# A change to a kernel

A Trainium2 kernel in raw Bass. Each change is traced through the code before it is run; then its result is given, and at the end why.

## The inputs

From the reference program:

~~~python
kernel_name = 'mk_macaron_d2_jaxref_r8_895da4'
~~~

The reference program's inputs, by name, type and shape:

~~~text
L0_attn_x: float32 [8, 256, 128]
L0_attn_qkv_w: float32 [384, 128]
L0_attn_qkv_b: float32 [384]
L0_attn_out_w: float32 [128, 128]
L0_attn_out_b: float32 [128]
L0_attn_decay_alpha: float32 [16]
L0_ffn_wqkv: float32 [2, 128, 1536]
L0_ffn_q_scale: float32 [2, 64]
L0_ffn_k_scale: float32 [2, 64]
L0_ffn_wo: float32 [2, 512, 128]
L0_ffn_ln_g: float32 [2, 128]
L0_ffn_ln_b: float32 [2, 128]
L0_ffn_w1: float32 [2, 128, 682]
L0_ffn_b1: float32 [2, 682]
L0_ffn_w2: float32 [2, 341, 128]
L0_ffn_b2: float32 [2, 128]
L1_attn_w_qkv: float32 [128, 384]
L1_attn_b_qkv: float32 [384]
L1_attn_w_gate: float32 [128, 128]
L1_attn_b_gate: float32 [128]
L1_attn_w_proj: float32 [128, 128]
L1_attn_b_proj: float32 [128]
L1_attn_ln_g: float32 [128]
L1_attn_ln_b: float32 [128]
L1_ffn_Ws1: float32 [128, 512]
L1_ffn_bs1: float32 [512]
L1_ffn_Ws2: float32 [256, 128]
L1_ffn_bs2: float32 [128]
L1_ffn_We1: float32 [12, 128, 768]
L1_ffn_be1: float32 [12, 768]
L1_ffn_We2: float32 [12, 384, 128]
L1_ffn_be2: float32 [12, 128]
L1_ffn_Wr: float32 [128, 12]
L1_ffn_br: float32 [12]
~~~

## The kernel

This version passes the check below. Parts that the changes do not touch are left out, as marked.

~~~python
from collections import namedtuple
from contextlib import ExitStack
import concourse.bass as bass
import itertools
import numpy as np
from concourse import mybir
F32 = mybir.dt.float32
U32 = mybir.dt.uint32
F16 = mybir.dt.float16
BF16 = mybir.dt.bfloat16
ALU = mybir.AluOpType
ACT = mybir.ActivationFunctionType
# ... lines 13 to 25 left out
AH, AD, ABLK = 16, 8, 32
# ... lines 27 to 38 left out
ph_pool x_new stats_raw stats_ready p_self rs_ready ln_done ln_ps q_ps k_ps v_ps vx1 sqk_done rq_ab rk_ab
qr_ready kadd_ready vx0 ssk_raw ss_ready rn_ready kr_ready qT_ps qT_ready kT_ps kT_ready v_ready sim_ready
# ... lines 41 to 64 left out
def constants():
# ... lines 66 to 75 left out
    blk, loc = pos // ABLK, pos % ABLK - ABLK // 2
    for r in range(4):
# ... lines 78 to 81 left out
        for b in range(SEQ // ABLK):
            side = np.sign(blk - b)
            atab[(r1 == (r + 1) % 4) & (u == b), 0, r] = -(ABLK * abs(blk - b) + side * loc) * (side != 0)
            atab[(r1 == (r + 1) % 4) & (u == b), 1, r] = blk == b
            atab[(r1 == (r + 2) % 4) & (u == b), 0, r] = blk == b
            atab[(r1 == (r + 2) % 4) & (u == b), 1, r] = np.sign(b - blk) * loc
# ... lines 88 to 104 left out
def build(nc, a, out):
    with ExitStack() as ctx:
# ... lines 107 to 223 left out
        both, lg = halves(flat(pA[1]))
# ... lines 225 to 269 left out
        def phase_end(eng, me, k):
            eng.drain().then_inc(done[me], 1)
            for other in engines:
                if other != me:
                    eng.wait_ge(done[other], k)
            eng.sem_inc(s.passed, 1)
# ... lines 276 to 444 left out
        def lo_pe(pe, l, pb):
            tb, hb = pb * NT, pb * NBATCH
            def hT_of(q):
                return uT[:, q * P:(q + 1) * P]
            def k_proj(q):
                n = tb + q
                if l:
                    pe.wait_ge(s.xT_done, hb - NBATCH + q // 2 + 1)
                if n:
                    pe.wait_ge(s.rk_ab, n)
                pe.matmul(BK[:, :], hT_of(q), wqkv_l(l, 1), start=True, stop=True).then_inc(s.k_ps, 1)
            def q_proj(q):
                n = tb + q
                if n:
                    pe.wait_ge(s.rq_ab, n)
                pe.matmul(BQ[:, :], hT_of(q), wqkv_l(l, 0), start=True, stop=True).then_inc(s.q_ps, 1)
            def v_proj(q):
                n = tb + q
                if q > 1:
                    pe.wait_ge(s.x1_done, n - 1)
                elif n:
                    pe.wait_ge(s.v_ready, n)
                pe.matmul(BV[:, :], hT_of(q), wqkv_l(l, 2), start=True, stop=True).then_inc(s.v_ps, 1)
            def q_turn(q):
                n = tb + q
                pe.wait_ge(s.qr_ready, n + 1)
                if n:
                    pe.wait_ge(s.kT_ready, n)
                for w in range(4):
                    m = pe.transpose(BT[:, w * P:(w + 1) * P], qr[:, w * P:(w + 1) * P], ident[:, :])
                m.then_inc(s.qT_ps, 1)
            def k_turn(q):
                n = tb + q
                pe.wait_ge(s.kr_ready, n + 1)
                pe.wait_ge(s.qT_ready, n + 1)
                for w in range(4):
                    m = pe.transpose(BT[:, w * P:(w + 1) * P], kr[:, w * P:(w + 1) * P], ident[:, :])
                m.then_inc(s.kT_ps, 1)
            def sims(q):
                c, t = lo_geometry(q)
                n = tb + q
                pe.wait_ge(s.kT_ready, n + 1)
                if n:
                    pe.wait_ge(s.exp_done, 2 * n)
                for blk in range(2):
                    for x in range(2):
                        rows, out = slice(64 * x, 64 * x + 64), slice(64 * blk, 64 * blk + 64)
                        pe.matmul(BS[x][out, :].rearrange("p (u k) -> p u k", u=4), ident_h[rows, :],
                                  bc(band_h[rows, 2 * t + blk, :].unsqueeze(1), [64, 4, P]),
                                  start=True, stop=False, skip_group_check=True)
                for u in range(4):
                    for blk in range(2):
                        for x in range(2):
                            rows = slice(64 * x, 64 * x + 64)
                            if t == 0:
                                keys = kT[c][rows, u, 0:P]
                            elif blk == 0:
                                keys = kT[c][rows, u, 64:192].rearrange("p (a k) -> p a k", a=2)[:, ::-1, :]
                            else:
                                keys = kT[c][rows, u, P:SEQ]
                            m = pe.matmul(BS[x][64 * blk:64 * blk + 64, u * P:(u + 1) * P],
                                          qT[c][rows, u, t * P + 64 * blk:t * P + 64 * blk + 64], keys,
                                          start=False, stop=True, skip_group_check=True)
                m.then_inc(s.sim_ready, 1)
            def turn(q, x):
                n = tb + q
                pe.wait_ge(s.probs_ready, 2 * n + x + 1)
                if n or x:
                    pe.wait_ge(s.pT_ready, 2 * n + x)
                pr = probs(q, x)
                for u in range(4):
                    m = pe.transpose(BP[:, u * P:(u + 1) * P], pr[:, u * P:(u + 1) * P], ident[:, :])
                m.then_inc(s.pT_ps, 1)
            def pv(q):
                c, t = lo_geometry(q)
                n = tb + q
                pe.wait_ge(s.pT_ready, 2 * n + 2)
                if n:
                    pe.wait_ge(s.o_ready, n)
                pe.wait_ge(s.v_ready, n + 1)
                if not n:
                    pe.wait_ge(s.wt_ready, TABLES["vec"])
                if n == 2 * NT:
                    pe.wait_ge(s.uT_ready, NCH + NBATCH)
                if t:
                    pe.wait_ge((s.vx0, s.vx1)[c], 32 * (n // 4 + 1))
                for u in range(4):
                    for blk in range(1 + t):
                        for x in range(2):
                            h = 2 * u + x
                            if t == 0:
                                v, cols = vv[c][:, 0, :], slice(u * P, (u + 1) * P)
                            else:
                                v = (vx[c][:, :], vv[c][:, 1, :])[blk]
                                cols = slice(u * P + 64 * blk, u * P + 64 * blk + 64)
                            m = pe.matmul(BO[64 * x:64 * x + 64, cols], v[:, h * LD:(h + 1) * LD], pT[x][:, cols],
                                          start=True, stop=True)
                m.then_inc(s.pv_done, 1)
            def out_proj(q):
                n = tb + q
                pe.wait_ge(s.o_ready, n + 1)
                if q + 1 < NT:
                    pe.wait_ge(s.v_ready, n + 2)
                else:
                    pe.wait_ge(s.x1_done, n)
                for w in range(4):
                    m = pe.matmul(BV[:, 0:D], oT[:, w, :], wo[:, l, w, :], start=(w == 0), stop=(w == 3))
                m.then_inc(s.y_ps, 1)
            def step(q):
                def has(d):
                    return 0 <= q + d < NT
                if has(2):
                    k_proj(q + 2)
                    q_proj(q + 2)
                if has(-1):
                    turn(q - 1, 0)
                if has(0):
                    sims(q)
                if has(-1):
                    turn(q - 1, 1)
                if has(1):
                    q_turn(q + 1)
                if has(-2):
                    out_proj(q - 2)
                if has(-1):
                    pv(q - 1)
                if has(0):
                    v_proj(q)
                if has(1):
                    k_turn(q + 1)
            return LoPe(step, k_proj, q_proj, q_turn, k_turn)
        def lo_dve(dve, l, pb):
            tb, hb = pb * NT, pb * NBATCH
            def rope(q, k):
                n = tb + q
                bank = (BQ, BK)[k]
                dve.wait_ge(s.sqk_done, 2 * n + 2 - k)
                if n:
                    dve.wait_ge((s.qr_ready, s.kadd_ready)[k], n)
                dve.tensor_tensor(heads(rab[:, 2 * k, :]), heads(bank[:, :]),
                                  bc(rtab[:, l, 2 * k, q % 2, :].unsqueeze(1), [P, LH, LD]), ALU.mult)
                dve.tensor_tensor(rab[:, 2 * k + 1, :].rearrange("p (h a d) -> p h a d", h=LH, a=2),
                                  flipped(bank[:, :]),
                                  bc(rtab[:, l, 2 * k + 1, q % 2, :].rearrange("p (o a d) -> p o a d", o=1, a=2),
                                     [P, LH, 2, LD // 2]), ALU.mult).then_inc((s.rq_ab, s.rk_ab)[k], 1)
            def norm(q, x):
                n = tb + q
                par = q % 2
                dve.wait_ge(s.exp_done, 2 * n + x + 1)
                dve.reciprocal(rden8[:, par, x, :], den8[:, par, x, :]).then_inc(s.rden_ready, 1)
                dve.wait_ge(s.rden_ready, 2 * n + x + 1)
                pr = probs(q, x).rearrange("p (u k) -> p u k", u=4)
                dve.tensor_tensor(pr, pr, bc(rden8[:, par, x, :].unsqueeze(2), [P, 4, P]), ALU.mult)\
                    .then_inc(s.probs_ready, 1)
            def squares(q):
                n = tb + q
                dve.wait_ge(s.sqk_done, 2 * n + 2)
                if n:
                    dve.wait_ge(s.ss_ready, n)
                dve.tensor_reduce(ss[:, 0, :], sq[:, :, :].rearrange("p a (h d) -> p (a h) d", d=LD), AX_X, ALU.add)\
                    .then_inc(s.ssk_raw, 1)
                dve.wait_ge(s.ssk_raw, n + 1)
                if n:
                    dve.wait_ge(s.rn_ready, n)
                dve.tensor_scalar(ss[:, 1, :], ss[:, 0, :], 1e-24, None, ALU.max).then_inc(s.ss_ready, 1)
            def maxima(q):
                n = tb + q
                par = q % 2
                dve.wait_ge(s.sim_ready, n + 1)
                for x in range(2):
                    dve.tensor_reduce(mx8[:, par, x, :], BS[x][:, :].rearrange("p (u k) -> p u k", u=4), AX_X, ALU.max,
# ... lines 616 to 620 left out
                                      rn[:, q % 4, 0, :].rearrange("p (u x) -> p x u", x=2)[:, x, :], ALU.mult)\
                        .then_inc(s.smax_ready, 1)
            def result(q):
                n = tb + q
                dve.wait_ge(s.y_ps, n + 1)
                dve.tensor_tensor(U[:, q, :], BV[:, 0:D], U[:, q, :], ALU.add).then_inc(s.x1_done, 1)
            def step(q):
                def has(d):
                    return 0 <= q + d < NT
                if has(-3):
                    result(q - 3)
                if has(1):
                    rope(q + 1, 0)
                    squares(q + 1)
                if has(-1):
                    norm(q - 1, 0)
                    norm(q - 1, 1)
                if has(2):
                    rope(q + 2, 1)
                if has(0):
                    maxima(q)
            return LoDve(step, rope, squares)
        def lo_act(act, l, pb):
            tb = pb * NT
            def square(q, k):
                n = tb + q
                if k == 1 and n:
                    act.wait_ge(s.ssk_raw, n)
                act.wait_ge((s.q_ps, s.k_ps)[k], n + 1)
                act.activation(sq[:, k, :], (BQ, BK)[k][:, :], ACT.Square).then_inc(s.sqk_done, 1)
            def o_out(q):
                n = tb + q
                act.wait_ge(s.pv_done, n + 1)
                if n:
                    act.wait_ge(s.y_ps, n)
                act.activation(oT[:, :, :].rearrange("p w t -> p (w t)"), BO[:, :], ACT.Copy).then_inc(s.o_ready, 1)
            def pt_out(q, x):
                n = tb + q
                act.wait_ge(s.pT_ps, 2 * n + x + 1)
                if n:
                    act.wait_ge(s.pv_done, n)
                act.activation(pT[x][:, :], BP[:, :], ACT.Copy).then_inc(s.pT_ready, 1)
            def qk_out(q, k):
                n = tb + q
                c, t = lo_geometry(q)
                act.wait_ge((s.qT_ps, s.kT_ps)[k], n + 1)
                if q > 3:
                    act.wait_ge(s.sim_ready, n - 3 + k)
                act.activation((qT, kT)[k][c][:, :, t * P:(t + 1) * P], BT[:, :].rearrange("p (w t) -> p w t", w=4),
                               ACT.Copy).then_inc((s.qT_ready, s.kT_ready)[k], 1)
            def exps(q, x):
                n = tb + q
                par = q % 2
                act.wait_ge(s.smax_ready, 2 * n + x + 1)
                if q > 1:
                    act.wait_ge(s.pT_ps, 2 * n + x - 3)
                pr = probs(q, x)
                for u in range(4):
                    m = act.activation(pr[:, u * P:(u + 1) * P], BS[x][:, u * P:(u + 1) * P], ACT.Exp,
                                       bias=nb8[:, par, x, u:u + 1], scale=rn[:, q % 4, 0, 2 * u + x:2 * u + x + 1],
                                       accum_out=den8[:, par, x, u:u + 1])
                m.then_inc(s.exp_done, 1)
            def v_out(q):
                n = tb + q
                c, t = lo_geometry(q)
                act.wait_ge(s.v_ps, n + 1)
                if q > 3:
                    act.wait_ge(s.pv_done, n - 2)
                act.activation(vv[c][:, t, :], BV[:, :], ACT.Copy).then_inc(s.v_ready, 1)
            def step(q):
                def has(d):
                    return 0 <= q + d < NT
                if has(2):
                    square(q + 2, 0)
                if has(-2):
                    o_out(q - 2)
                if has(-1):
                    pt_out(q - 1, 1)
                if has(1):
                    qk_out(q + 1, 0)
                if has(0):
                    exps(q, 0)
                    exps(q, 1)
                if has(1):
                    qk_out(q + 1, 1)
                if has(3):
                    square(q + 3, 1)
                if has(0):
                    v_out(q)
                    pt_out(q, 0)
            return LoAct(step, square, qk_out)
        def lo_pool(pool, l, pb):
            tb = pb * NT
            def k_scaled(q):
                n = tb + q
                pool.wait_ge(s.kadd_ready, n + 1)
                pool.wait_ge(s.rn_ready, n + 1)
                if n:
                    pool.wait_ge(s.kT_ps, n)
                pool.tensor_tensor(heads(kr[:, :]), heads(kadd[:, :]),
                                   bc(rn[:, q % 4, 1, :].unsqueeze(2), [P, LH, LD]), ALU.mult).then_inc(s.kr_ready, 1)
            def k_sum(q):
                n = tb + q
                pool.wait_ge(s.rk_ab, n + 1)
                if n:
                    pool.wait_ge(s.kr_ready, n)
                pool.tensor_tensor(kadd[:, :], rab[:, 2, :], rab[:, 3, :], ALU.add).then_inc(s.kadd_ready, 1)
            def q_sum(q):
                n = tb + q
                pool.wait_ge(s.rq_ab, n + 1)
                if n:
                    pool.wait_ge(s.qT_ps, n)
                pool.tensor_tensor(qr[:, :], rab[:, 0, :], rab[:, 1, :], ALU.add).then_inc(s.qr_ready, 1)
            def power(q):
                n = tb + q
                pool.wait_ge(s.ss_ready, n + 1)
                if q > 3:
                    pool.wait_ge(s.exp_done, 2 * n - 6)
                pool.tensor_tensor(rn[:, q % 4, :, :], ss[:, 1, :].rearrange("p (a h) -> p a h", a=2),
                                   mhalf[:, :].rearrange("p (a h) -> p a h", a=2), ALU.pow).then_inc(s.rn_ready, 1)
            def step(q):
                def has(d):
                    return 0 <= q + d < NT
                if has(0):
                    k_scaled(q)
                if has(1):
                    if q:
                        pool.wait_ge(s.smax_ready, 2 * (tb + q))
                    k_sum(q + 1)
                    q_sum(q + 1)
                    power(q + 1)
            return LoPool(step, k_sum, q_sum, power)
        MT, MG, MY, MX = B[3], (B[4], B[5], B[6]), B[7], B[2]
        H = cut(14336, NT, D)
        def gl_of(b, c, n):
            return gl[0:n, c, (b % 2) * SEQ:(b % 2 + 1) * SEQ]
        def act_of(b, c, n):
            return act_b[0:n, c, (b % 2) * SEQ:(b % 2 + 1) * SEQ]
        def ff_pe(pe, l, pb):
            hb = pb * NBATCH
            def turned(b):
                pe.wait_ge(s.hn_ready, hb + b + 1)
                if b:
                    pe.wait_ge(s.hT2_ready, hb + b)
                else:
                    pe.wait_ge(s.kT_ready, (pb + 1) * NT)
                for t in range(2):
                    m = pe.transpose(MT[:, t * P:(t + 1) * P], hn[:, t * P:(t + 1) * P], ident[:, :])
                m.then_inc(s.hnT_ps, 1)
            def up(b):
                pe.wait_ge(s.hT2_ready, hb + b + 1)
                for c, (h0, n) in enumerate(HCH):
                    if b:
                        pe.wait_ge(s.act_ready, 3 * (hb + b - 1) + c + 1)
                    elif c == 0:
                        pe.wait_ge(s.exp_done, 2 * (pb + 1) * NT)
                        pe.wait_ge(s.ld_w, 16 * (pb + 1))
                    elif c == 2:
                        pe.wait_ge(s.pT_ready, 2 * (pb + 1) * NT)
                    for g in range(2):
                        m = pe.matmul(MG[c][0:n, g * SEQ:(g + 1) * SEQ], w1[:, g * HID + h0:g * HID + h0 + n], hT2[:, :],
                                      start=True, stop=True)
                    m.then_inc(s.up_ps, 1)
            def down(b):
                pe.wait_ge(s.act_ready, 3 * (hb + b) + 3)
                if b:
                    pe.wait_ge(s.x2_ready, hb + b)
                else:
                    pe.wait_ge(s.o_ready, (pb + 1) * NT)
                for t in range(2):
                    for c, (h0, n) in enumerate(HCH):
                        m = pe.matmul(MY[:, t * P:(t + 1) * P], act_of(b, c, n)[:, t * P:(t + 1) * P], w2[0:n, l, c, :],
# ... lines 793 to 920 left out
                pool.tensor_scalar(rs[:, k, ns], mv[:, ns, 1], LN_EPS, 0.0, ALU.add, ALU.add).then_inc(s.p_self, 1)
                pool.wait_ge(s.p_self, next(p_own))
                pool.tensor_tensor(rs[:, k + 1, ns], rs[:, k, ns], mhalf[:, 0:2], ALU.pow).then_inc(sem, 1)
            def h_power(b):
                pool.wait_ge(s.m_stats, hb + b + 1)
                power(b, 0, s.m_rs)
            def bias(b):
                ub = U[:, 2 * b:2 * b + 2, :]
                pool.wait_ge(s.h_ld, 48 * (hb + b + 1))
                pool.tensor_tensor(ub, ub, bc(b2_row[:, l:l + 1, :], [P, 2, D]), ALU.add).then_inc(s.x1b_ready, 1)
            def x_power(b):
                pool.wait_ge(s.stats_ready, RS_AT[pb] + b + 1)
                power(b, 2, s.rs_ready)
            def step(j):
                if 0 <= j + 2 < NBATCH:
                    h_power(j + 2)
                if 0 <= j < NBATCH:
                    bias(j)
                if l and 0 <= j - 1 < NBATCH:
                    x_power(j - 1)
            return step
        def site_pe(pe, site, ph):
            lo0, ff0 = lo_pe(pe, 0, 2 * site), ff_pe(pe, 0, 2 * site)
            lo1, ff1 = lo_pe(pe, 1, 2 * site + 1), ff_pe(pe, 1, 2 * site + 1)
            if not site:
                pe.wait_ge(s.ld_pe, 16 * N_PE)
                xe_turned(pe, 0, 0, BO)
                pe.wait_ge(s.uT_ready, 1)
                lo0.step(-2)
                xe_turned(pe, 0, 1, BP)
                lo0.k_proj(1)
                xe_turned(pe, 0, 2, BO)
                lo0.q_proj(1)
                lo0.q_turn(0)
                lo0.k_turn(0)
                pe.wait_ge(s.uT_ready, 2)
                xe_turned(pe, 0, 3, BP)
                pe.wait_ge(s.wt_ready, TABLES["casts"])
                lo0.step(0)
                pe.wait_ge(s.uT_ready, NCH)
                vec_turned(pe)
            else:
                aa = aa_pe(pe)
                for n in range(NA + 1):
                    aa.step(n)
                lo0.k_proj(0)
                lo0.q_proj(0)
                aa.step(NA + 1)
                aa.step(NA + 2)
                lo0.k_proj(1)
                aa.step(NA + 3)
                lo0.q_proj(1)
                lo0.q_turn(0)
                lo0.k_turn(0)
                lo0.step(0)
                xe_turned(pe, 1, NBATCH - 1, BO)
            for q in range(1, NT):
                lo0.step(q)
            ff0(-1)
            lo0.step(NT)
            ff0(0)
            lo0.step(NT + 1)
            for j in range(1, 5):
                ff0(j)
            lo1.k_proj(0)
            lo1.q_proj(0)
            ff0(5)
            ff0(6)
            lo1.k_proj(1)
            ff0(7)
            lo1.q_turn(0)
            lo1.q_proj(1)
            ff0(8)
            lo1.k_turn(0)
            ff0(9)
            for q in range(NT):
                lo1.step(q)
            ff1(-1)
            lo1.step(NT)
            ff1(0)
            lo1.step(NT + 1)
            for j in range(1, NBATCH + 4):
                ff1(j)
            phase_end(pe, "pe", ph)
        ALPHA_AT = 6
        def site_dve(dve, site, ph):
            coef = COEF[1 + 2 * site]
            lo0, ff0 = lo_dve(dve, 0, 2 * site), ff_dve(dve, 0, 2 * site, coef)
            lo1, ff1 = lo_dve(dve, 1, 2 * site + 1), ff_dve(dve, 1, 2 * site + 1, coef)
            if not site:
                first_tokens(dve)
                dve.wait_ge(s.ld_x, 16)
                xe_moments(dve, 0, 0)
                xe_normed(dve, 0, 0)
                dve.wait_ge(s.ld_xr, 48)
                xe_moments(dve, 0, 1)
                xe_moments(dve, 0, 2)
                xe_normed(dve, 0, 1)
                dve.wait_ge(s.ld_first, 16 * N_FIRST)
                rotary(dve, 0, (2, 3))
                rotary(dve, 0, (0, 1))
                dve.wait_ge(s.wt_ready, TABLES["k0"])
                lo0.rope(0, 1)
                lo0.squares(0)
                dve.wait_ge(s.wt_ready, TABLES["q0"])
                lo0.rope(0, 0)
                xe_normed(dve, 0, 2)
                xe_moments(dve, 0, 3)
                casts(dve)
                lo0.rope(1, 1)
                xe_normed(dve, 0, 3)
                lo0.step(0)
                vec_out(dve)
                rotary(dve, 1, range(4))
            else:
                first_tokens(dve)
                aa = aa_dve(dve)
                for n in range(NA + 1):
                    aa.step(n)
                lo0.rope(0, 1)
                aa.step(NA + 1)
                lo0.rope(0, 0)
                dve.wait_ge(s.a_norm, 2 * NBATCH)
                lo0.squares(0)
                aa.step(NA + 2)
                aa.step(NA + 4)
                lo0.rope(1, 1)
                xe_normed(dve, 1, NBATCH - 1)
                lo0.step(0)
            for q in range(1, NT - 1):
                lo0.step(q)
                if q == ALPHA_AT and not site:
                    dve.wait_ge(s.ld_late, 16 * N_LATE)
                    dve.scalar_tensor_tensor(alpha_w[:, 0, :], alpha[:, :], -1.0, alpha[:, :], ALU.mult, ALU.min)\
                        .then_inc(s.alpha_ready, 1)
            ff0(-2)
            lo0.step(NT - 1)
            ff0(-1)
            lo0.step(NT)
            lo0.step(NT + 1)
            ff0(0)
            lo0.step(NT + 2)
            for j in range(1, 6):
                ff0(j)
            if not site:
                dve.wait_ge(s.wt_ready, TABLES["l1"])
            lo1.rope(0, 1)
            ff0(6)
            lo1.rope(0, 0)
            lo1.squares(0)
            ff0(7)
            lo1.rope(1, 1)
            ff0(8)
            for q in range(NT - 1):
                lo1.step(q)
            ff1(-2)
            lo1.step(NT - 1)
            ff1(-1)
            lo1.step(NT)
            lo1.step(NT + 1)
            ff1(0)
            lo1.step(NT + 2)
            for j in range(1, NBATCH + 2):
                ff1(j)
            if not site:
                dve.wait_ge(s.alpha_ready, 3)
                dve.scalar_tensor_tensor(alpha[:, :], alpha[:, :], 0.0, alpha_w[:, 2, :], ALU.max, ALU.add)\
                    .then_inc(s.alpha_ready, 1)
            phase_end(dve, "dve", ph)
        def site_act(act, site, ph):
            lo0, ff0 = lo_act(act, 0, 2 * site), ff_act(act, 0, 2 * site)
            lo1, ff1 = lo_act(act, 1, 2 * site + 1), ff_act(act, 1, 2 * site + 1)
            act.preload_act_table(ACT.Exp)
            if not site:
                xe_out(act, 0, 0, BO)
                lo0.square(0, 1)
                lo0.square(0, 0)
                xe_out(act, 0, 1, BP)
                lo0.square(1, 1)
                xe_out(act, 0, 2, BO)
                lo0.square(1, 0)
                lo0.qk_out(0, 0)
                lo0.qk_out(0, 1)
                xe_out(act, 0, 3, BP)
                lo0.square(2, 1)
                lo0.step(0)
            else:
                aa = aa_act(act)
                for n in range(NA + 1):
                    aa.step(n)
                lo0.square(0, 1)
                lo0.square(0, 0)
                aa.step(NA + 1)
                aa.step(NA + 2)
                lo0.square(1, 1)
                aa.step(NA + 3)
                lo0.square(1, 0)
                lo0.qk_out(0, 0)
                lo0.qk_out(0, 1)
                lo0.square(2, 1)
                lo0.step(0)
                xe_out(act, 1, NBATCH - 1, BO)
            for q in range(1, NT):
                lo0.step(q)
                if q == ALPHA_AT + 3 and not site:
                    act.wait_ge(s.alpha_ready, 1)
                    act.activation(alpha_w[:, 1, :], alpha_w[:, 0, :], ACT.Exp).then_inc(s.alpha_ready, 1)
            lo0.step(NT)
            ff0(-1)
            act.preload_act_table(ACT.Gelu)
            lo0.step(NT + 1)
            for j in range(5):
                ff0(j)
            lo1.square(0, 1)
            ff0(5)
            lo1.square(0, 0)
            ff0(6)
            ff0(7)
            act.preload_act_table(ACT.Exp)
            lo1.square(1, 1)
            lo1.qk_out(0, 0)
            ff0(8)
            lo1.square(1, 0)
            ff0(9)
            lo1.qk_out(0, 1)
            lo1.square(2, 1)
            for q in range(NT):
                lo1.step(q)
            lo1.step(NT)
            ff1(-1)
            act.preload_act_table(ACT.Gelu)
            lo1.step(NT + 1)
            for j in range(NBATCH):
                ff1(j)
            if not site:
                act.wait_ge(s.alpha_ready, 2)
                act.activation(alpha_w[:, 2, :], alpha_w[:, 1, :], ACT.Ln, bias=1.0).then_inc(s.alpha_ready, 1)
            for j in range(NBATCH, NBATCH + 3):
                ff1(j)
            phase_end(act, "act", ph)
        def site_pool(pool, site, ph):
            lo0, ff0 = lo_pool(pool, 0, 2 * site), ff_pool(pool, 0, 2 * site)
            lo1, ff1 = lo_pool(pool, 1, 2 * site + 1), ff_pool(pool, 1, 2 * site + 1)
            if not site:
                pool.wait_ge(s.zeroed, 2)
                for c in range(NCH - 1):
                    xe_power(pool, 0, c)
                lo0.k_sum(0)
                lo0.power(0)
                lo0.q_sum(0)
                xe_power(pool, 0, NCH - 1)
            else:
                aa_pool(pool)
                lo0.step(-1)
            if site:
                xe_power(pool, 1, NBATCH - 1)
                pool.wait_ge(s.a_simT, NA)
            lo0.step(0)
            for t in range(0, NT, 2):
                pool.memset(H[0:1, t, 64:D], 0.0).then_inc(s.zeroed, 1)
            for q in range(1, NT):
                lo0.step(q)
            pool.wait_ge(s.ld_late, 16 * N_LATE)
            for j in range(-2, 8):
                ff0(j)
            for q in range(-1, NT):
                lo1.step(q)
            for j in range(-2, NBATCH + 1):
                ff1(j)
                if not site and 0 <= j < NBATCH:
                    if j == 0:
                        pool.wait_ge(s.x1_done, 2 * NT)
                    pool.memset(vs[:, 2 * j:2 * j + 2, :, AD + 1:32], 0.0)
                    pool.memset(vs[:, 2 * j:2 * j + 2, :, AD:AD + 1], 1.0)
            phase_end(pool, "pool", ph)
        def site_sync(sp, site):
            for l in range(DEPTH):
                pb = l + site * DEPTH
                if pb:
                    sp.wait_ge(s.up_ps, 3 * NBATCH * pb)
                sp.dma_start(w1[:, :], a["L0_ffn_w1"][l, :, :]).then_inc(s.ld_w, 16)
                if not l:
                    sp.wait_ge(s.zeroed, N_ZEROED + (site + 1) * NT // 2)
                for b in range(NBATCH + 2):
                    if b < NBATCH:
                        lo_keys(sp, pb, b)
                    if b > 1:
                        h_rows(sp, pb, b - 2)
        def lo_keys(sp, pb, b):
            c = b % 2
            n = pb * NT + 2 * b
            sp.wait_ge(s.v_ready, n + 2)
            if n > 2:
                sp.wait_ge(s.pv_done, n - 2)
            sp.dma_start(vx[c][0:64, :], vv[c][0:64, 1, :]).then_inc((s.vx0, s.vx1)[c], 16)
            sp.dma_start(vx[c][64:128, :], vv[c][64:128, 0, :]).then_inc((s.vx0, s.vx1)[c], 16)
        def h_rows(sp, pb, b):
            t0 = 2 * b
            sp.wait_ge(s.x1_done, pb * NT + t0 + 2)
            if pb + b:
                sp.wait_ge(s.h_ld, 48 * (pb * NBATCH + b))
            if pb % 2:
                sp.wait_ge(s.hn_ready, (pb - 1) * NBATCH + b + 1)
            sp.dma_start(H[:, t0:t0 + 2, 0:64], U[:, t0:t0 + 2, 0:64]).then_inc(s.h_ld, 16)
            sp.dma_start(H[1:P, t0:t0 + 2, 64:D], U[0:P - 1, t0:t0 + 2, 64:D]).then_inc(s.h_ld, 16)
            sp.dma_start(H[0:1, t0 + 1, 64:D], U[P - 1:P, t0, 64:D]).then_inc(s.h_ld, 16)
        def ap_pe(pe, ph):
            pe.wait_ge(s.ld_late, 16 * N_LATE)
            for c in range(4):
                t = pe.transpose(B[3][:, c * P:(c + 1) * P], aw_rows[:, c, :], ident[:, :])
            t.then_inc(s.vec_ps, 1)
            pe.wait_ge(s.wt_ready, TABLES["aw"])
            for c in range(NCH):
                bq, bk, bv = B[4 * (c % 2):4 * (c % 2) + 3]
                if c > 1:
                    pe.wait_ge(s.aq_ready, c - 1)
                    pe.wait_ge(s.av_ready, c - 1)
                for k, bank in enumerate((bq, bk)):
                    m = pe.matmul(bank[:, :], awT[:, k, :], uT[:, c * CH:(c + 1) * CH], start=True, stop=True)
                m.then_inc(s.aq_ps, 1)
                for j in range(CT):
                    t = c * CT + j
                    m = pe.matmul(bv[:, j * P:(j + 1) * P], uT[:, t * P:(t + 1) * P], awT[:, 2, :],
                                  start=True, stop=True)
                m.then_inc(s.av_ps, 1)
            phase_end(pe, "pe", ph)
        def ap_act(act, ph):
            act.preload_act_table(ACT.Exp)
            for c in range(NCH):
                cs = slice(c * CH, (c + 1) * CH)
                act.wait_ge(s.aq_ps, c + 1)
                act.activation(qTa[:, cs], B[4 * (c % 2)][:, :], ACT.Identity, bias=vec[:, V_QKVB:V_QKVB + 1],
                               scale=AD ** -0.5)
                act.activation(kTa[:, cs], B[4 * (c % 2) + 1][:, :], ACT.Identity,
                               bias=vec[:, V_QKVB + 1:V_QKVB + 2]).then_inc(s.aq_ready, 1)
            phase_end(act, "act", ph)
        def ap_dve(dve, ph):
            dve.wait_ge(s.ld_late, 16 * N_LATE)
            dve.wait_ge(s.vec_ps, 2)
            dve.tensor_copy(awT[:, :, :].rearrange("p c d -> p (c d)"), B[3][:, :]).then_inc(s.wt_ready, 1)
            dve.wait_ge(s.alpha_ready, 4)
            dve.tensor_tensor(gl_flat[:, 0:AH * ABLK].rearrange("p (h d) -> p h d", h=AH),
                              bc(adiag[:, :].unsqueeze(1), [P, AH, ABLK]), bc(alpha[:, :].unsqueeze(2), [P, AH, ABLK]),
                              ALU.mult)
            dve.tensor_tensor(apick[:, :, :], acon[:, 12:12 + 4 * AH].rearrange("p (r h) -> p r h", r=4),
                              bc(alpha[:, :].unsqueeze(1), [P, 4, AH]), ALU.mult).then_inc(s.alpha_ready, 1)
            dve.wait_ge(s.alpha_ready, 5)
            dve.tensor_reduce(acoef[:, 0, :], apick[:, :, :], AX_X, ALU.add).then_inc(s.alpha_ready, 1)
            dve.wait_ge(s.alpha_ready, 6)
            for k in range(2):
                m = dve.scalar_tensor_tensor(acoef[:, 1 + k, :], acoef[:, 0, :], -1.0, acon[:, 4 + 4 * k:8 + 4 * k],
                                             ALU.add, ALU.mult)
            m.then_inc(s.alpha_ready, 1)
            dve.wait_ge(s.alpha_ready, 7)
            for k in range(2):
                m = dve.scalar_tensor_tensor(atab[:, k, :, :], bc(acoef[:, 1 + k, :].unsqueeze(2), [P, 4, SEQ]), 1.0,
                                             atab[:, k, :, :], ALU.add, ALU.mult)
            m.then_inc(s.alpha_ready, 1)
# ... lines 1279 to 1285 left out
            phase_end(dve, "dve", ph)
# ... lines 1287 to 1501 left out
        def ap_pool(pool, ph):
# ... lines 1503 to 1505 left out
            phase_end(pool, "pool", ph)
# ... lines 1507 to 1959 left out
        def la_pe(pe, ph):
# ... lines 1961 to 2039 left out
            def has(c):
                return 0 <= c < NCH
# ... lines 2042 to 2071 left out
        def la_act(act, ph):
# ... lines 2073 to 2092 left out
            def v_out(c):
                act.wait_ge(s.n_vps, c + 1)
                if c > 1:
                    act.wait_ge(s.n_num, 2 * c - 2)
                act.activation(vA[c % 2][:, :, 0:D], LB_V[:, :].rearrange("p (t d) -> p t d", t=CT), ACT.Copy)\
                    .then_inc(s.n_v, 1)
# ... lines 2099 to 2106 left out
            def has(c):
                return 0 <= c < NCH
# ... lines 2109 to 2115 left out
            for i in range(-1, NCH + 2):
                if has(i - 1):
                    o_out(i - 1)
                if has(i + 1):
                    exps(i + 1)
                    v_out(i + 1)
                if has(i - 2):
                    x_out(i - 2)
        def la_dve(dve, ph):
# ... lines 2125 to 2190 left out
            def has(c):
                return 0 <= c < NCH
# ... lines 2193 to 2214 left out
        def la_pool(pool, ph):
# ... lines 2216 to 2315 left out
~~~

## The check

Each version is built for the chip and then run in the instruction-level simulator with its race detector on. The run must end, and the outputs must be finite and agree with the reference within bounds. A version can fail by a data race, a semaphore race, a deadlock, NaN or inf, wrong values, a read of memory that it has not written, or a refusal by the build. The simulator fills memory that was never written with NaN and refuses most reads of bytes that still belong to an earlier tile.

## Change 1, to the kernel above

~~~diff
--- before.py
+++ after.py
@@ -1001,7 +1001,6 @@
             lo1.step(NT + 1)
             for j in range(1, NBATCH + 4):
                 ff1(j)
-            phase_end(pe, "pe", ph)
         ALPHA_AT = 6
         def site_dve(dve, site, ph):
             coef = COEF[1 + 2 * site]
@@ -1086,7 +1085,6 @@
                 dve.wait_ge(s.alpha_ready, 3)
                 dve.scalar_tensor_tensor(alpha[:, :], alpha[:, :], 0.0, alpha_w[:, 2, :], ALU.max, ALU.add)\
                     .then_inc(s.alpha_ready, 1)
-            phase_end(dve, "dve", ph)
         def site_act(act, site, ph):
             lo0, ff0 = lo_act(act, 0, 2 * site), ff_act(act, 0, 2 * site)
             lo1, ff1 = lo_act(act, 1, 2 * site + 1), ff_act(act, 1, 2 * site + 1)
@@ -1157,7 +1155,6 @@
                 act.activation(alpha_w[:, 2, :], alpha_w[:, 1, :], ACT.Ln, bias=1.0).then_inc(s.alpha_ready, 1)
             for j in range(NBATCH, NBATCH + 3):
                 ff1(j)
-            phase_end(act, "act", ph)
         def site_pool(pool, site, ph):
             lo0, ff0 = lo_pool(pool, 0, 2 * site), ff_pool(pool, 0, 2 * site)
             lo1, ff1 = lo_pool(pool, 1, 2 * site + 1), ff_pool(pool, 1, 2 * site + 1)
@@ -1192,7 +1189,6 @@
                         pool.wait_ge(s.x1_done, 2 * NT)
                     pool.memset(vs[:, 2 * j:2 * j + 2, :, AD + 1:32], 0.0)
                     pool.memset(vs[:, 2 * j:2 * j + 2, :, AD:AD + 1], 1.0)
-            phase_end(pool, "pool", ph)
         def site_sync(sp, site):
             for l in range(DEPTH):
                 pb = l + site * DEPTH
~~~

### Trace

1. The diff, in order.
   - Hunk 1, `site_pe`: drops `phase_end(pe, "pe", ph)` after the last `ff1(j)`.
   - Hunk 2, `site_dve`: drops the same call after the final `alpha_ready` increment.
   - Hunk 3, `site_act`: drops it after `ff1` for j = NBATCH to NBATCH+2.
   - Hunk 4, `site_pool`: drops it after the `vs` memsets.
   - Semaphores touched are `done["pe"]`, `done["dve"]`, `done["act"]`, `done["pool"]` and `s.passed`. No buffer, shape or index changes.

2. What leaves with each call. The helper runs `eng.drain().then_inc(done[me], 1)`, then for each other engine `eng.wait_ge(done[other], k)`, then `eng.sem_inc(s.passed, 1)`. Each removed call therefore takes out a drain, one increment of the engine's own `done`, the waits on the other engines and one increment of `passed`. A site builder runs for each site, as `if not site` and `2 * site` show, so each engine loses one increment per site phase.

3. Who still uses these semaphores? `ap_pe`, `ap_act`, `ap_dve` and `ap_pool` all end with `phase_end(..., ph)`. Their `ph` is passed straight to `k`, the threshold on the others' `done`. The helper and these callers are unchanged. The caller that numbers the phases is left out, but the diff does not touch it.

4. Counting in the kernel before the change. `done` rises by one per phase and is never cleared in the printed helper. For the wait to be a barrier in phase p, `k` must be p. The site 0 phase brings every `done` to 1 with k = 1; the ap phase follows, as it reads `alpha_ready` 4 and `uT` produced by site 0, and brings every `done` to 2 with k = 2. The second site goes on from there.

5. Counting after the change. Site 0 increments nothing. At the end of ap, the PE queue drains and sets `done["pe"]` to 1, then waits for another engine's `done` to reach 2. DVE, ACT and Pool do likewise, each having given only 1. Any second increment of an engine would lie behind its own wait on the others. The four queues wait on one another and no printed line supplies the missing unit.

6. Could `k` be small enough to close this? If ap received k = 1, then in the unedited kernel its waits would already be met by site 0's increments and would order nothing at the end of ap. A threshold of one per phase is what the helper's form `wait_ge(done[other], k)` asks for. The numbering line is left out, so this step stays an inference, though a strong one.

7. Do the engines reach the end of ap? `ap_pe` waits for `ld_late` and then `wt_ready`; `ap_dve` waits for `vec_ps` 2, which `vec_turned` and the B[3] transposes supply, and `alpha_ready` 4, given in `site_dve`'s last instruction. `ap_act` waits on `aq_ps`. These waits are on named counters whose printed increments remain. Nothing printed blocks earlier, apart from any unseen wait on `s.passed`, which would only block sooner.

8. Does the missing barrier also leave memory unordered? In ap's c = 0, `bv` is `B[2]`, the same bank as `MX`. PE writes it after `wt_ready`, which is ordered after DVE's site work. The Trainium skill's PSUM page says two engines on one bank and quadrant collide, reads included. Whether the last reader of `MX` is ACT is in lines left out. If it is, PE's write has no printed order after that read.

9. Other overlaps: `ap_dve` writes `gl_flat`, and `ap_act` writes `qTa` and `kTa`; their last site users and any aliases are in lines left out. For B[3], `turned` waits `hT2_ready` for the previous batch, and the last `up` waits for the last batch, so the ap transposes into B[3] follow that read. That place closes.

10. Weighing. A data race in ap is possible and would come earlier in time, but its deciding readers are not printed. The shortfall of one in each `done` follows from printed lines and holds on every schedule. The forecast is that the engines hang at the end of the phase after site 0, with a race as the chief rival.

Verdict before the run: it deadlocks (chance of passing: 3 in 100).

### Result

The version failed with a data race.

~~~text
PsumBankConflict: PSUM bank conflict (core 0): PE WRITE(bank2) and the earlier Activation READ(bank2) both use PSUM bank 2, partitions 0-31, and nothing orders them: the earlier instruction is Activation instruction #610 and engine PE is only synchronized with Activation instructions through #609.
Prior Instruction I-14408 : ACT Activation wait:S[xT_ps]>=16 out=[dt.float32@uT_set+1792:[[2048, 128], [1, 256]]] in=[dt.float32@bank2_set:[[512, 128], [1, 256]], 0, 1, 0] func=ActivationFunctionType.Copy  update:S[xT_done]++1
Current Instruction I-4573 :  PE Matmult out=[dt.float32@bank2_set:[[512, 128], [1, 128]]] in=[dt.float32@awT_set+256:[[512, 128], [1, 128]], dt.float32@uT_set:[[2048, 128], [1, 128]]] start_tensor_calc=True stop_tensor_calc=True tile_size=(128, 128) tile_position=(0, 0) 
~~~

## Why change 1 failed

Another version passed the same check. Against the failing version:

~~~diff
--- before.py
+++ after.py
@@ -526,10 +526,10 @@
                     pe.wait_ge(s.wt_ready, TABLES["vec"])
                 if n == 2 * NT:
                     pe.wait_ge(s.uT_ready, NCH + NBATCH)
-                if t:
-                    pe.wait_ge((s.vx0, s.vx1)[c], 32 * (n // 4 + 1))
-                for u in range(4):
-                    for blk in range(1 + t):
+                for blk in range(t, -1, -1):
+                    if t and not blk:
+                        pe.wait_ge((s.vx0, s.vx1)[c], 32 * (n // 4 + 1))
+                    for u in range(4):
                         for x in range(2):
                             h = 2 * u + x
                             if t == 0:
@@ -701,12 +701,13 @@
                 if has(0):
                     exps(q, 0)
                     exps(q, 1)
+                if has(0):
+                    v_out(q)
                 if has(1):
                     qk_out(q + 1, 1)
                 if has(3):
                     square(q + 3, 1)
                 if has(0):
-                    v_out(q)
                     pt_out(q, 0)
             return LoAct(step, square, qk_out)
         def lo_pool(pool, l, pb):
@@ -1001,6 +1002,7 @@
             lo1.step(NT + 1)
             for j in range(1, NBATCH + 4):
                 ff1(j)
+            phase_end(pe, "pe", ph)
         ALPHA_AT = 6
         def site_dve(dve, site, ph):
             coef = COEF[1 + 2 * site]
@@ -1085,6 +1087,7 @@
                 dve.wait_ge(s.alpha_ready, 3)
                 dve.scalar_tensor_tensor(alpha[:, :], alpha[:, :], 0.0, alpha_w[:, 2, :], ALU.max, ALU.add)\
                     .then_inc(s.alpha_ready, 1)
+            phase_end(dve, "dve", ph)
         def site_act(act, site, ph):
             lo0, ff0 = lo_act(act, 0, 2 * site), ff_act(act, 0, 2 * site)
             lo1, ff1 = lo_act(act, 1, 2 * site + 1), ff_act(act, 1, 2 * site + 1)
@@ -1155,6 +1158,7 @@
                 act.activation(alpha_w[:, 2, :], alpha_w[:, 1, :], ACT.Ln, bias=1.0).then_inc(s.alpha_ready, 1)
             for j in range(NBATCH, NBATCH + 3):
                 ff1(j)
+            phase_end(act, "act", ph)
         def site_pool(pool, site, ph):
             lo0, ff0 = lo_pool(pool, 0, 2 * site), ff_pool(pool, 0, 2 * site)
             lo1, ff1 = lo_pool(pool, 1, 2 * site + 1), ff_pool(pool, 1, 2 * site + 1)
@@ -1189,6 +1193,7 @@
                         pool.wait_ge(s.x1_done, 2 * NT)
                     pool.memset(vs[:, 2 * j:2 * j + 2, :, AD + 1:32], 0.0)
                     pool.memset(vs[:, 2 * j:2 * j + 2, :, AD:AD + 1], 1.0)
+            phase_end(pool, "pool", ph)
         def site_sync(sp, site):
             for l in range(DEPTH):
                 pb = l + site * DEPTH
~~~

The message names the pair. ACT instruction I-14408, a `Copy` that waits for `xT_ps` to reach 16 and increments `xT_done`, reads bank 2 into `uT`. PE then writes bank 2 with an `awT`/`uT` matmul. Its operands, `awT` at +256 and `uT` at +0, with a 128-column output, fit the first `bv` matmul of `ap_pe` at c = 0, j = 0, where `bv` is `B[2]`; `MX` is the same `B[2]`.

At c = 0 the `if c > 1` waits are skipped. The only waits ahead are `ld_late` and `wt_ready`, neither of which ACT's last copy feeds on any printed line. PE is ordered with ACT only through #609, and the copy is #610, one later. In the passing kernel `phase_end(act, ...)` drained ACT and raised `done["act"]`, and PE's `phase_end` waited for it.

The repair's four restored `phase_end` lines cure it: PE again waits for ACT's drained signal. The rule comes from the message, and the Trainium skill's PSUM page agrees that two engines on one bank and quadrant collide. A chip is exposed: overlap would raise `PSUM_COLLISION`, and the matmul could overwrite data before the copy reads it. The copy writes columns 1792 to 2047 of `uT` and this matmul reads columns 0 to 127, so the reported conflict is over the bank alone. Whether the timing overlaps is not run.

The trace in hindsight. Step 8 found the right bank, write and hazard, then left it open because the last reader of `MX` was not printed; step 10 ranked it below the deadlock. The message supplied that reader. The printed code already showed a stronger sign: with the barriers gone, the c = 0 trip of `ap_pe` carries no wait on any ACT counter before it writes `B[2]` and reads `uT`.

Steps 4 and 5 counted `done` soundly on the inference that `k` counts phases, but the hang they predict lies at the end of ap, after the unordered `bv` write. The ranking assumed a certain later stop beats a possible earlier race, although a race detector reports missing order at the access itself. The run stopped before the hang could show, so it is not run. The passing version has no such shortfall, since all four calls return. Step 9's remark on B[3] was not contradicted.

To carry over. When a phase barrier is removed, check the next phase's first writes to each PSUM bank for a remaining wait on that bank's last reader before counting the semaphore shortfall at the next barrier, because the race is met first.
